# A change to a kernel

A Trainium2 kernel in Tile. Each change is traced through the code before it is run; then its result is given, and at the end why.

## The inputs

From the reference program:

~~~python
kernel_name = 'mk_seq_preln_d1_jaxref_r4_3aadac'
_drawn_inputs = setup_inputs
def setup_inputs(seed: int=0):
    np.random.seed(seed)
    _w = jnp.asarray
    def _L0_attn_setup():
        import jax, jax.numpy as jnp
        import numpy as np
        B, S, D = (4, 256, 512)
        H, G = (16, 2)
        HD = D // H
        def rotate_half(x):
            x1, x2 = (x[..., :x.shape[-1] // 2], x[..., x.shape[-1] // 2:])
            return jnp.concatenate([-x2, x1], axis=-1)
        key = jax.random.key(seed)
        ks = jax.random.split(key, 9)
        scale = 0.02
        return {'x': jax.random.normal(ks[0], (B, S, D), jnp.float32), 'wq': jax.random.normal(ks[1], (D, D), jnp.float32) * scale, 'bq': jnp.zeros((D,), jnp.float32), 'wk': jax.random.normal(ks[2], (D, G * HD), jnp.float32) * scale, 'bk': jnp.zeros((G * HD,), jnp.float32), 'wv': jax.random.normal(ks[3], (D, G * HD), jnp.float32) * scale, 'bv': jnp.zeros((G * HD,), jnp.float32), 'wo': jax.random.normal(ks[4], (D, D), jnp.float32) * scale, 'bo': jnp.zeros((D,), jnp.float32)}
    _L0_attn_in = _L0_attn_setup()
    def _L0_ffn_setup():
        import jax, jax.numpy as jnp
        import numpy as np
        E4M3_MAX = 448.0
        def _quant_e4m3(t):
            amax = jnp.max(jnp.abs(t)).astype(jnp.float32)
            scale = jnp.maximum(amax / E4M3_MAX, 1e-12)
            fp8 = (t.astype(jnp.float32) / scale).astype(jnp.float8_e4m3fn)
            return (fp8, scale)
        def _scaled_mm(a_fp8, b_fp8, sa, sb):
            acc = jnp.matmul(a_fp8.astype(jnp.float32), b_fp8.astype(jnp.float32))
            return (acc * (sa * sb)).astype(jnp.bfloat16)
        key = jax.random.key(seed)
        k1, k2 = jax.random.split(key)
        x = jax.random.normal(k1, (4, 512, 512), dtype=jnp.bfloat16)
        weight = (jax.random.normal(k2, (512, 512), dtype=jnp.bfloat16) * 0.02).astype(jnp.bfloat16)
        return {'x': x, 'weight': weight}
    _L0_ffn_in = _L0_ffn_setup()
    _d = {'L0_attn_x': _L0_attn_in['x'], 'L0_attn_wq': _L0_attn_in['wq'], 'L0_attn_bq': _L0_attn_in['bq'], 'L0_attn_wk': _L0_attn_in['wk'], 'L0_attn_bk': _L0_attn_in['bk'], 'L0_attn_wv': _L0_attn_in['wv'], 'L0_attn_bv': _L0_attn_in['bv'], 'L0_attn_wo': _L0_attn_in['wo'], 'L0_attn_bo': _L0_attn_in['bo'], 'L0_ffn_weight': _L0_ffn_in['weight']}
    _x0 = _d['L0_attn_x']
    _d['L0_attn_x'] = jax.random.normal(jax.random.fold_in(jax.random.key(seed), 1), (2, 2048, 512), dtype=_x0.dtype)
    del _x0
    return _d
def setup_inputs(seed=0):
    import zlib
    import numpy as np
    out = dict(_drawn_inputs(seed))
    spreads = {'L0_attn_bq': (0.0, 0.8),
     'L0_attn_bk': (0.0, 0.8),
     'L0_attn_bv': (0.0, 0.1),
     'L0_attn_bo': (0.0, 0.1)}
    factors = {'L0_attn_wq': 8.0, 'L0_attn_wk': 8.0, 'L0_attn_wv': 8.0}
    for name, (base, spread) in spreads.items():
        noise = np.random.default_rng([zlib.crc32(name.encode()), seed]).standard_normal(out[name].shape)
        drawn = base * np.exp(spread * noise) if base else spread * noise
        out[name] = jnp.asarray(drawn.astype(out[name].dtype))
    for name, factor in factors.items():
        out[name] = (out[name] * factor).astype(out[name].dtype)
    return out
~~~

## The kernel

This version passes the check below.

~~~python
from contextlib import ExitStack
import concourse.bass as bass
import concourse.tile as tile
from concourse import bass_isa, mybir
from concourse._compat import with_exitstack
from concourse.masks import make_identity
F32 = mybir.dt.float32
F32R = mybir.dt.float32r
BF16 = mybir.dt.bfloat16
U32 = mybir.dt.uint32
AF = mybir.ActivationFunctionType
ALU = mybir.AluOpType
AX = mybir.AxisListType
P = 128
HEADS = 16
GROUPS = 2
HD = 32
TB = 512
NT = TB // P
EPS = 1e-5
E4M3_MAX = 448.0
@with_exitstack
def preln_attn_fp8_ffn_kernel(
    ctx: ExitStack,
    tc: tile.TileContext,
    x: bass.AP,
    wq: bass.AP,
    bq: bass.AP,
    wk: bass.AP,
    bk: bass.AP,
    wv: bass.AP,
    bv: bass.AP,
    wo: bass.AP,
    bo: bass.AP,
    w_ffn: bass.AP,
    cos_t: bass.AP,
    sin_t: bass.AP,
    rot_t: bass.AP,
    out: bass.AP,
):
    nc = tc.nc
    B, S, D = x.shape
    NB = S // TB
    NTS = S // P
    NKB = S // TB
    DC = D // P
    NBLK = B * NB
    QUADS = HEADS // 4
    KD = GROUPS * HD
    SCALE = 1.0 / HD
    HB = 256
    HT = HB // P
    HALVES = TB // HB
    ROUND = 4
    ROUNDS = NTS // ROUND
    LEAD = 4
    ON_PE, ON_DVE, OTHER = "PE", "DVE", "other"
    LATER = "later"
    BACK = HB
    const = ctx.enter_context(tc.tile_pool(name="const", bufs=1))
    xpool = ctx.enter_context(tc.tile_pool(name="x", bufs=3))
    keys = ctx.enter_context(tc.tile_pool(name="keys", bufs=1))
    wide = ctx.enter_context(tc.tile_pool(name="wide", bufs=1))
    ppool = ctx.enter_context(tc.tile_pool(name="p", bufs=4))
    papool = ctx.enter_context(tc.tile_pool(name="pa", bufs=5))
    w2 = ctx.enter_context(tc.tile_pool(name="w2", bufs=6))
    cs = ctx.enter_context(tc.tile_pool(name="cs", bufs=1))
    small = ctx.enter_context(tc.tile_pool(name="small", bufs=4))
    dram = ctx.enter_context(tc.tile_pool(name="dram", bufs=1, space=bass.MemoryType.DRAM))
    ps_t = ctx.enter_context(tc.tile_pool(name="ps_t", bufs=1, space=bass.MemoryType.PSUM))
    ps_s = ctx.enter_context(tc.tile_pool(name="ps_s", bufs=1, space=bass.MemoryType.PSUM))
    ps_av = ctx.enter_context(tc.tile_pool(name="ps_av", bufs=1, space=bass.MemoryType.PSUM))
    def t2(name, dtype=F32):
        return w2.tile([P, TB], dtype, tag="w2", name=name)
    spread = [0]
    S_BANKS = 3
    s_next = [0]
    lent = [S_BANKS - 1]
    def s_bank():
        if s_next[0] == lent[0]:
            s_next[0] = (s_next[0] + 1) % S_BANKS
        tag = f"s{s_next[0]}"
        s_next[0] = (s_next[0] + 1) % S_BANKS
        return tag
    def bank(name, dtype=F32):
        shape = [P, TB * 4 // mybir.dt.size(dtype)] if dtype != F32 else [P, TB]
        if attending[0]:
            if lent[0] is None:
                lent[0] = s_next[0]
            return ps_s.tile(shape, dtype, tag=f"s{lent[0]}", name=name)
        if name[:2] in ("pk", "pq"):
            pool, tag = (ps_av, "av") if name[1] == "k" else (ps_s, f"s{S_BANKS - 1}")
            return pool.tile(shape, dtype, tag=tag, name=name)
        spread[0] += 1
        return ps_t.tile(shape, dtype, tag="EO"[spread[0] % 2], name=name)
    def give_back():
        if attending[0]:
            lent[0] = None
    x_in = x.rearrange("b (n t p) d -> (b n) p t d", t=NT, p=P)
    y_out = out.rearrange("b (n t p) d -> (b n) p t d", t=NT, p=P)
    def load_x(n, name):
        t = xpool.tile([P, NT, D], F32, tag="x", name=f"x_{name}_{n}")
        nc.sync.dma_start(t, x_in[n])
        return t
    x_kv = {0: load_x(0, "kv")}
    wkv_sb = const.tile([P, DC, 2 * KD], F32, tag="wkv", name="wkv_sb")
    nc.scalar.dma_start(wkv_sb[:, :, :KD], wk.rearrange("(c p) n -> p c n", p=P))
    nc.scalar.dma_start(wkv_sb[:, :, KD:], wv.rearrange("(c p) n -> p c n", p=P))
    bkv_sb = const.tile([2 * KD, 1], F32, tag="bkv", name="bkv_sb")
    bq_sb = const.tile([P, DC], F32, tag="bq", name="bq_sb")
    with nc.allow_non_contiguous_dma(reason="biases onto partitions"):
        nc.scalar.dma_start(bkv_sb[:KD], bk.rearrange("(p o) -> p o", o=1))
        nc.scalar.dma_start(bkv_sb[KD:], bv.rearrange("(p o) -> p o", o=1))
    rot_sb = const.tile([P, P], F32, tag="rot", name="rot_sb")
    nc.scalar.dma_start(rot_sb, rot_t)
    attending = [False]
    def load_tables(n):
        blk = n % NB
        if attending[0]:
            csb = cs.tile([P, 2, TB], F32, tag="cs", name=f"cs_{n}")
        else:
            csb = papool.tile([P, 2, TB], F32, tag="pa", name=f"cs_{n}")
        nc.sync.dma_start(csb[:, 0, :], cos_t[:, blk * TB : (blk + 1) * TB])
        nc.sync.dma_start(csb[:, 1, :], sin_t[:, blk * TB : (blk + 1) * TB])
        return csb
    tables = {0: load_tables(0)}
    x_kv[1] = load_x(1, "kv")
    wq_sb = const.tile([P, DC, D], F32, tag="wq", name="wq_sb")
    nc.scalar.dma_start(wq_sb, wq.rearrange("(c p) n -> p c n", p=P))
    with nc.allow_non_contiguous_dma(reason="biases onto partitions"):
        nc.scalar.dma_start(bq_sb, bq.rearrange("(c p) -> p c", p=P))
    tables[1] = load_tables(1)
    x_kv[2] = load_x(2, "kv")
    wo_sb = const.tile([P, DC, D], F32, tag="wo", name="wo_sb")
    bo_sb = const.tile([P, D], F32, tag="bo", name="bo_sb")
    ident = const.tile([P, P], F32, tag="ident", name="ident")
    make_identity(nc, ident)
    ident_bf = const.tile([P, P], BF16, tag="ident_bf", name="ident_bf")
    nc.vector.tensor_copy(ident_bf, ident)
    neg_half = const.tile([P, NT], F32, tag="neg_half", name="neg_half")
    nc.gpsimd.memset(neg_half, -0.5)
    ones = const.tile([P, HD], F32, tag="ones", name="ones")
    nc.gpsimd.memset(ones, 1.0)
    sel = const.tile([P, 4, P], F32R, tag="sel", name="sel")
    nc.gpsimd.memset(sel.bitcast(F32), 0.0)
    for j in range(4):
        nc.gpsimd.memset(sel[j * HD : j * HD + 2, j, :].bitcast(F32), -1.0)
    mrow = const.tile([P, HB], F32R, tag="mrow", name="mrow")
    nc.gpsimd.memset(mrow.bitcast(F32), 0.0)
    def layernorm_stats(src, mean, rstd, name, tiles=range(NT)):
        stats = small.tile([P, NT, 6], F32, tag="stats", name=f"stats_{name}")
        mv = small.tile([P, NT, 2], F32, tag="mv", name=f"mv_{name}")
        for i in tiles:
            yield ON_DVE
            nc.vector.bn_stats(stats[:, i, :], src[:, i, :])
            nc.vector.bn_aggr(mv[:, i, :], stats[:, i, :])
        at = slice(tiles[0], tiles[-1] + 1)
        var = small.tile([P, NT], F32, tag="var", name=f"var_{name}")
        nc.vector.tensor_scalar(var[:, at], mv[:, at, 1], EPS, None, ALU.add)
        nc.vector.tensor_copy(mean[:, at], mv[:, at, 0])
        nc.gpsimd.tensor_tensor(rstd[:, at], var[:, at], neg_half[:, at], ALU.pow)
        if attending[0]:
            yield LATER
    def quantized_scale(amax, scale, inv, name):
        across = bank(f"across_{name}")
        nc.tensor.transpose(across[:1, :P], amax, ident)
        whole = small.tile([1, 1], F32, tag="whole", name=f"whole_{name}")
        nc.vector.tensor_reduce(whole, across[:1, :P], AX.X, ALU.max)
        give_back()
        down = bank(f"down_{name}")
        nc.tensor.matmul(down[:, :1], sel[:1, 0, :].bitcast(F32), whole, start=True, stop=True)
        nc.vector.tensor_scalar(scale, down[:, :1], -1.0 / E4M3_MAX, 1e-12, ALU.mult, ALU.max)
        give_back()
        nc.vector.reciprocal(inv, scale)
    def round_e4m3(dst, v, magic):
        nc.vector.tensor_scalar(
            magic.bitcast(U32), v.bitcast(U32), 0x7F800000, None, ALU.bitwise_and
        )
        nc.vector.tensor_scalar(magic, magic, 2.0**-6, 1.5 * 2.0**20, ALU.max, ALU.mult)
        yield ON_DVE
        nc.vector.tensor_tensor(v, v, magic, ALU.add)
        nc.vector.tensor_tensor(dst, v, magic, ALU.subtract)
    def halves(src, rows, name):
        hi = t2(f"hi_{name}", F32R)
        lo = t2(f"lo_{name}", F32R)
        nc.scalar.copy(hi[:rows], src)
        nc.gpsimd.tensor_tensor(lo[:rows], src, hi[:rows].bitcast(F32), ALU.subtract)
        return hi, lo
    mean1 = const.tile([P, NBLK, NT], F32, tag="mean1", name="mean1")
    rstd1 = const.tile([P, NBLK, NT], F32, tag="rstd1", name="rstd1")
    def normalized(n, xt, xnT, name):
        def normalize(i):
            if attending[0]:
                xn = t2(f"xn_{name}_{i}")
            else:
                xn = ppool.tile([P, 2, TB], F32, tag="p", name=f"xn_{name}_{i}")[:, 0, :]
            nc.vector.tensor_scalar(
                xn,
                xt[:, i, :],
                mean1[:, n, i : i + 1],
                rstd1[:, n, i : i + 1],
                ALU.subtract,
                ALU.mult,
            )
            return xn
        for i in range(0, NT, 2):
            xn = {}
            for h in (i, i + 1):
                yield ON_DVE
                xn[h] = normalize(h)
            for h in (i, i + 1):
                yield ON_PE
                tp = bank(f"tp_{name}_{h}")
                for c in range(DC):
                    nc.tensor.transpose(
                        tp[:, c * P : (c + 1) * P], xn[h][:, c * P : (c + 1) * P], ident
                    )
                nc.scalar.copy(
                    xnT[:, :, h * P : (h + 1) * P], tp.rearrange("p (c t) -> p c t", c=DC)
                )
                give_back()
    def product(dst, lhs, rhs, chunks=DC):
        for c in range(chunks):
            yield ON_PE
            nc.tensor.matmul(dst, lhs(c), rhs(c), start=(c == 0), stop=(c == chunks - 1))
    sign = const.tile([P, 1], F32, tag="sign", name="sign")
    nc.vector.tensor_reduce(sign, rot_sb, AX.X, ALU.add)
    nc.vector.tensor_scalar(sign, sign, -1.0, None, ALU.mult)
    def swapped(q, rows, name):
        t = t2(f"sw_{name}")
        half = HD // 2
        for at in range(0, rows, half):
            to = at ^ half
            nc.sync.dma_start(t[to : to + half, :], q[at : at + half, :])
        return t
    def rotate(t, csb, rows):
        nc.vector.scalar_tensor_tensor(
            t[:rows], t[:rows], sign[:rows], csb[:rows, 1, :], ALU.mult, ALU.mult
        )
    def rotated(q, csb, name):
        yield ON_PE
        r = bank(f"r_{name}")
        nc.tensor.matmul(r, rot_sb, q, start=True, stop=True)
        yield ON_DVE
        u = t2(f"u_{name}")
        nc.vector.tensor_tensor(u, r, csb[:, 1, :], ALU.mult)
        return u
    def rope(dst, q, u, rows, csb):
        nc.gpsimd.tensor_tensor(q[:rows], q[:rows], csb[:rows, 0, :], ALU.mult)
        nc.gpsimd.tensor_tensor(dst, u[:rows], q[:rows], ALU.add)
    stacked = {
        what: keys.tile([P, GROUPS, S], F32R, tag=what, name=what) for what in ("kS", "dkS")
    }
    halves_far = {
        (what, b): dram.tile([KD, 2, S], F32, tag=f"{what}_far_{b}", name=f"{what}_far_{b}")
        for what in ("kS", "dkS")
        for b in range(B)
    }
    vX = {}
    kx = const.tile([KD, BACK + TB], F32, tag="kx", name="kx")
    def stack(dst, src):
        for r, part in enumerate(src):
            nc.sync.dma_start(dst(slice(r * HD, (r + 1) * HD)).bitcast(F32), part)
    def fetch_keys(what, b, g):
        far = halves_far[what, b]
        stack(
            lambda rows: stacked[what][rows, g, :],
            [far[g * HD : (g + 1) * HD, h, :] for h in (0, 0, 1, 1)],
        )
    xnT_far = {
        n: dram.tile([P, DC, TB], F32, tag=f"xnT_far_{n}", name=f"xnT_far_{n}")
        for n in range(1, NBLK)
    }
    def load_xnT(n):
        t = xpool.tile([P, DC, TB], F32, tag="x", name=f"xnT_q_{n}")
        nc.sync.dma_start(t, xnT_far[n])
        return t
    def project_kv(n, xt, xnT, csb):
        b, blk = divmod(n, NB)
        yield from layernorm_stats(xt, mean1[:, n, :], rstd1[:, n, :], f"1_{n}")
        yield from normalized(n, xt, xnT, f"kv_{n}")
        if n > 0:
            nc.sync.dma_start(xnT_far[n], xnT)
        if b not in vX:
            vX[b] = wide.tile([P, NTS, GROUPS, HD], F32, tag="vX", name=f"vX_{b}", bufs=2)
        pk = bank(f"pk_{n}")
        yield from product(pk, lambda c: wkv_sb[:, c, :], lambda c: xnT[:, c, :])
        if blk == 0:
            nc.gpsimd.memset(kx[:, :BACK], 0.0)
        else:
            nc.gpsimd.tensor_copy(kx[:, :BACK], kx[:, TB:])
        kv = t2(f"kv_{n}")
        nc.scalar.activation(kv, pk, AF.Identity, bias=bkv_sb)
        give_back()
        if attending[0]:
            u = swapped(kv, KD, f"k_{n}")
        else:
            u = yield from rotated(kv, csb, f"k_{n}")
        yield ON_PE
        tv = bank(f"tv_{n}")
        for i in range(NT):
            nc.tensor.transpose(tv[:, i * P : (i + 1) * P], kv[:, i * P : (i + 1) * P], ident)
        nc.scalar.copy(
            vX[b][:, blk * NT : (blk + 1) * NT, :, :].rearrange("p i g d -> p i (g d)"),
            tv.rearrange("p (i k) -> p i k", i=NT)[:, :, KD:],
        )
        give_back()
        if attending[0]:
            beside.insert(0, Job(stack_keys(n, kv, u, csb), due=step[0] + 2))
        else:
            yield from stack_keys(n, kv, u, csb)
    def stack_keys(n, kv, u, csb):
        b, blk = divmod(n, NB)
        if attending[0]:
            yield ON_DVE
            rotate(u, csb, KD)
        rope(kx[:, BACK:], kv, u, KD, csb)
        cols = slice(blk * TB, (blk + 1) * TB)
        for what in ("kS", "dkS"):
            yield OTHER
            if what == "kS":
                src = kx[:, BACK:]
            else:
                src = t2(f"dk_{n}")[:KD]
                nc.gpsimd.tensor_tensor(src, kx[:, BACK:], kx[:, :TB], ALU.subtract)
            if attending[0]:
                yield LATER
                yield OTHER
            far = halves_far[what, b]
            for h, part in enumerate(halves(src, KD, f"{what}_{n}")):
                nc.sync.dma_start(far[:, h, cols], part[:KD].bitcast(F32))
            if b == 0:
                far = far.rearrange("(g d) h t -> d h g t", g=GROUPS)
                stack(
                    lambda rows: stacked[what][rows, :, cols],
                    [far[:, h, :, cols] for h in (0, 0, 1, 1)],
                )
        keys_done.add(n)
    keys_done = set()
    q_raw = {}
    def project_q(n, xnT, csb):
        q = wide.tile([P, QUADS, TB], F32, tag="q", name=f"q_{n}", bufs=2)
        for m in range(QUADS):
            pq = bank(f"pq_{n}_{m}")
            yield from product(
                pq, lambda c, m=m: wq_sb[:, c, m * P : (m + 1) * P], lambda c: xnT[:, c, :]
            )
            raw = q[:, m, :]
            nc.scalar.activation(raw, pq, AF.Identity, bias=bq_sb[:, m : m + 1])
            give_back()
            if attending[0]:
                u = swapped(raw, P, f"q_{n}_{m}")
                beside.insert(0, Job(turn(n, m, raw, u, csb), due=step[0] + 2))
            else:
                u = yield from rotated(raw, csb, f"q_{n}_{m}")
                rope(raw, raw, u, P, csb)
                q_raw[n, m] = raw
    def turn(n, m, raw, u, csb):
        yield ON_DVE
        rotate(u, csb, P)
        rope(raw, raw, u, P, csb)
        q_raw[n, m] = raw
    quads = [(n, quad) for n in range(NBLK) for quad in range(QUADS)]
    units = [(k, half) for k in range(len(quads)) for half in range(HALVES)]
    qst = {}
    def stack_queries(k):
        n, quad = quads[k]
        hi, lo = halves(q_raw.pop((n, quad)), P, f"q_{n}_{quad}")
        qst[k] = wide.tile([P, 4, TB], F32R, tag="qst", name=f"qst_{k}", bufs=2)
        far = dram.tile([P, 2, TB], F32, tag=f"q_far_{k % 2}", name=f"q_far_{k}")
        for h, part in enumerate((hi, lo)):
            nc.sync.dma_start(far[:, h, :], part.bitcast(F32))
        far = far.rearrange("(j d) h t -> d h j t", j=4)
        stack(lambda rows: qst[k][rows, :, :], [far[:, h, :, :] for h in (0, 1, 0, 1)])
    def batch(k):
        return quads[k][0] // NB
    def group(k):
        return quads[k][1] // (QUADS // GROUPS)
    split = []
    def split_maxima():
        if split:
            mview, mx = split.pop()
            nc.vector.tensor_tensor(
                mview[:, :, :, 1], mx, mview[:, :, :, 0].bitcast(F32), ALU.subtract
            )
    def scores_for_maxima():
        for u, (k, half) in enumerate(units):
            part = small.tile([P, HT, 4, NKB], F32, tag="part", name=f"part_{u}", bufs=3)
            order = [(i, kb) for i in range(HT) for kb in range(NKB)]
            for i, kb in order if u else sorted(order, key=lambda at: at[1]):
                for j in range(4):
                    s = ps_s.tile([P, TB], F32, tag=s_bank(), name=f"s_{u}_{i}_{kb}_{j}")
                    at = (half * HT + i) * P
                    nc.tensor.matmul(
                        s,
                        qst[k][:, j, at : at + P],
                        stacked["kS"][:, group(k), kb * TB : (kb + 1) * TB],
                        start=True,
                        stop=True,
                    )
                    nc.vector.tensor_reduce(part[:, i, j, kb : kb + 1], s, AX.X, ALU.max)
                    if j == 1:
                        split_maxima()
                        yield u
                if (i, kb) == (HT - 1, NKB - 1):
                    mview = mrow.rearrange("p (i j r) -> p i j r", i=HT, j=4)
                    mx = small.tile([P, HT, 4], F32, tag="mx", name=f"mx_{u}")
                    nc.vector.tensor_reduce(mx, part, AX.X, ALU.max)
                    nc.scalar.copy(mview[:, :, :, 0], mx)
                    split.append((mview, mx))
                yield u
    maxima = {}
    def gather_maxima(u):
        split_maxima()
        tp = ps_s.tile([P, TB], F32, tag=s_bank(), name=f"mtp_{u}")
        for i in range(HT):
            nc.tensor.transpose(
                tp[:, i * P : (i + 1) * P], mrow[:, i * P : (i + 1) * P].bitcast(F32), ident
            )
        mT = wide.tile([P, HB], F32R, tag="mT", name=f"mT_{u}")
        nc.scalar.copy(mT, tp[:, :HB])
        maxima[u] = mT
    mean2 = const.tile([P, NBLK, NT], F32, tag="mean2", name="mean2")
    rstd2 = const.tile([P, NBLK, NT], F32, tag="rstd2", name="rstd2")
    amax2 = const.tile([P, NBLK * NT], F32, tag="amax2", name="amax2")
    y_far = [
        dram.tile([P, NT, D], F32, tag=f"y_far_{n}", name=f"y_far_{n}") for n in range(NBLK - 2)
    ]
    y_near = {}
    def add_bias(xt, i):
        nc.gpsimd.tensor_tensor(xt[:, i, :], xt[:, i, :], bo_sb, ALU.add)
    def add_output(n, xt, attn, i, dims=range(DC)):
        po = bank(f"po_{n}_{i}_{dims[0]}")
        yield from product(
            po,
            lambda c: attn[:, dims[c], i * P : (i + 1) * P],
            lambda c: wo_sb[:, dims[c], :],
            len(dims),
        )
        yield ON_DVE
        nc.vector.tensor_tensor(xt[:, i, :], po, xt[:, i, :], ALU.add)
        give_back()
    def second_norm(n, xt, tiles=range(NT)):
        yield from layernorm_stats(
            xt, mean2[:, n, :], rstd2[:, n, :], f"2_{n}_{tiles[0]}", tiles
        )
        ends = small.tile([P, NT, 2], F32, tag="ends", name=f"ends_{n}_{tiles[0]}")
        for i in tiles:
            for e, op in enumerate((ALU.max, ALU.min)):
                yield ON_DVE
                nc.vector.tensor_reduce(ends[:, i, e : e + 1], xt[:, i, :], AX.X, op)
        at = slice(tiles[0], tiles[-1] + 1)
        yield ON_DVE
        for e in range(2):
            end = ends[:, at, e]
            nc.vector.tensor_tensor(end, end, mean2[:, n, at], ALU.subtract)
            nc.vector.tensor_tensor(end, end, rstd2[:, n, at], ALU.mult)
        nc.vector.tensor_reduce(
            amax2[:, n * NT + tiles[0] : n * NT + tiles[-1] + 1],
            ends[:, at, :],
            AX.X,
            ALU.max,
            apply_absolute_value=True,
        )
    def finish_block(n, attn):
        yield OTHER
        xt = x_res.pop(n)
        for i in range(NT):
            add_bias(xt, i)
            yield from add_output(n, xt, attn, i)
        if n < len(y_far):
            nc.sync.dma_start(y_far[n], xt)
        else:
            y_near[n] = xt
        beside.append(Job(ending(second_norm(n, xt), f"res_{n}")))
        if n == NBLK - 2:
            fetch_y(0, xpool, "x")
            fetch_y(1, wide, "xnT")
            fetch_y(2, wide, "q", bufs=2)
            fetch_y(3, wide, "attn", bufs=2)
    def finish_most(n, xt, attn):
        for i in range(NT):
            add_bias(xt, i)
            yield from add_output(n, xt, attn, i, range(DC - 1))
    def finish_rest(n, xt, attn, half):
        tiles = range(half * HT, (half + 1) * HT)
        for i in tiles:
            yield from add_output(n, xt, attn, i, range(DC - 1, DC))
        beside.append(Job(second_norm(n, xt, tiles)))
        y_near[n] = xt
    def fetch_y(n, pool, tag, **more):
        y_near[n] = pool.tile([P, NT, D], F32, tag=tag, name=f"y_{n}", **more)
        nc.sync.dma_start(y_near[n], y_far[n])
    w_scale = const.tile([P, 1], F32, tag="w_scale", name="w_scale")
    wT = const.tile([P, DC, D], BF16, tag="wT", name="wT")
    def prepare_weight(w_all):
        w = [w_all[:, o, :] for o in range(DC)]
        wmax = small.tile([P, DC], F32, tag="wmax", name="wmax")
        for o in range(DC):
            yield ON_DVE
            nc.vector.tensor_reduce(
                wmax[:, o : o + 1], w[o], AX.X, ALU.max, apply_absolute_value=True
            )
        wmax1 = small.tile([P, 1], F32, tag="wmax1", name="wmax1")
        nc.vector.tensor_reduce(wmax1, wmax, AX.X, ALU.max)
        yield LATER
        yield ON_PE
        inv = const.tile([P, 1], F32, tag="winv", name="winv")
        quantized_scale(wmax1, w_scale, inv, "w")
        for o in range(DC):
            yield ON_DVE
            v = t2(f"w_scaled_{o}")
            nc.vector.tensor_scalar(v, w[o], inv, None, ALU.mult)
            magic = t2(f"w_magic_{o}")
            yield from round_e4m3(w[o], v, magic)
            yield ON_PE
            tp = bank(f"wtp_{o}", BF16)[:, :D].rearrange("p (c t) -> p c t", c=DC)
            for c in range(DC):
                nc.tensor.transpose(tp[:, c, :], w[o][:, c * P : (c + 1) * P], ident_bf)
            nc.scalar.copy(wT[:, :, o * P : (o + 1) * P], tp)
            give_back()
    def run(steps):
        for _ in steps:
            pass
    def wide_block(tag, name, bufs=1):
        return wide.tile([P, DC, TB], F32, tag=tag, name=name, bufs=bufs)
    def together(*runs):
        live = list(runs)
        while live:
            for steps, n in list(live):
                for _ in range(n):
                    if next(steps, "end") == "end":
                        live.remove((steps, n))
                        break
    def first(steps, n):
        for _ in range(n):
            if next(steps, "end") == "end":
                return
            yield
    FRONT = 1 + 3 * NT
    MIDDLE = DC + 1
    QUERIES = DC + 2
    scores = scores_for_maxima()
    PART = HT * 2
    with tc.manual_schedule():
        xnT = {
            0: wide_block("xnT", "xnT_kv_0"),
            1: wide_block("attn", "xnT_kv_1", 2),
            2: wide_block("attn", "xnT_kv_2", 2),
        }
        kv = {n: project_kv(n, x_kv[n], xnT[n], tables[n]) for n in (0, 1)}
        q0 = project_q(0, xnT[0], tables[0])
        run(first(kv[0], FRONT))
        together((kv[0], 1), (first(kv[1], FRONT), 2))
        x_kv[3] = load_x(3, "kv")
        kv[2] = project_kv(2, x_kv[2], xnT[2], load_tables(2))
        queries = first(q0, 1 + QUERIES)
        together((kv[1], 1), (queries, 1), (first(kv[2], FRONT), 2))
        assert (0, 0) in q_raw
        stack_queries(0)
        nc.sync.dma_start(wo_sb, wo.rearrange("(c p) n -> p c n", p=P))
        nc.sync.dma_start(bo_sb, bo.partition_broadcast(P))
        queries = first(q0, QUERIES)
        together((kv[2], 1), (queries, 1))
        kv[3] = project_kv(3, x_kv[3], wide_block("q", "xnT_kv_3", 2), load_tables(3))
        together((first(kv[3], FRONT), 2), (first(scores, PART), 1))
        together((first(kv[3], MIDDLE), 1), (first(scores, PART), 1))
        together((kv[3], 1), (first(scores, PART), 1))
        run(first(scores, PART))
        gather_maxima(0)
    attending[0] = True
    class Job:
        def __init__(self, steps, kind=None, due=0):
            self.steps = steps
            self.due = due
            self.kind = kind
            if kind is None:
                self.step()
        def step(self):
            self.kind = next(self.steps, None)
            if self.kind == LATER:
                self.due = step[0] + 1
                self.kind = next(self.steps)
    step = [0]
    queue = [Job(q0, ON_PE)]
    beside = []
    finishing = []
    attn_of = {}
    def fill(kind, pieces=1):
        for _ in range(pieces):
            able = [
                (jobs, job)
                for jobs, some in ((finishing, 1), (queue, 1), (beside, len(beside)))
                for job in jobs[:some]
                if job.kind in (kind, OTHER) and job.due <= step[0]
            ]
            if able:
                jobs, job = able[0]
                job.step()
                if job.kind is None:
                    jobs.remove(job)
    x_res = {}
    x_taken, x_done, x_asked = [], set(), set()
    def advance():
        for jobs in (queue, beside):
            if jobs:
                jobs[0].step()
                if jobs[0].kind is None:
                    jobs.pop(0)
    def take_x(name):
        while len(x_taken) >= 3 and x_taken[-3] not in x_done:
            advance()
        x_taken.append(name)
    def ending(steps, name):
        yield from steps
        x_done.add(name)
    def later(project, n, x, *makes):
        yield OTHER
        made = [make() for make in makes]
        csb = load_tables(n)
        yield from project(n, x, *made, csb)
    def enqueue(u):
        k, half = units[u]
        n, quad = quads[k]
        if half == 0 and quad == 0:
            if NB + n < NBLK:
                m = NB + n
                take_x(f"kv_{m}")
                make = lambda m=m: wide_block("xnT", f"xnT_kv_{m}")
                steps = later(project_kv, m, load_x(m, "kv"), make)
                queue.append(Job(ending(steps, f"kv_{m}")))
            if n + 1 < NBLK:
                take_x(f"q_{n + 1}")
                steps = later(project_q, n + 1, load_xnT(n + 1))
                queue.append(Job(ending(steps, f"q_{n + 1}")))
            if n == NBLK - 2:
                take_x("w")
                w_all = xpool.tile([P, DC, D], BF16, tag="x", name="w_ffn")
                nc.sync.dma_start(w_all, w_ffn.rearrange("(c p) k -> p c k", p=P))
                queue.append(Job(ending(prepare_weight(w_all), "w")))
        soon = len(queue) <= 2 and u % (QUADS * HALVES) > 0 or n == NBLK - 1
        free = len(x_taken) < 3 or x_taken[-3] in x_done
        if n > 0 and n - 1 not in x_asked and soon and (free or len(queue) <= 1):
            x_asked.add(n - 1)
            take_x(f"res_{n - 1}")
            x_res[n - 1] = load_x(n - 1, "res")
            if n == NBLK - 1:
                take_x(f"res_{n}")
                x_res[n] = load_x(n, "res")
        if n == NBLK - 1 and quad == 3 and half == 0:
            for m, what in ((4, "kS"), (5, "dkS")):
                y_near[m] = stacked[what][:, 0, :].bitcast(F32).rearrange(
                    "p (i d) -> p i d", i=NT
                )
                nc.sync.dma_start(y_near[m], y_far[m])
        if half == 0:
            if k + 1 < len(quads) and k + 1 not in qst:
                while quads[k + 1] not in q_raw:
                    advance()
                stack_queries(k + 1)
            b = batch(k)
            if b + 1 < B and n == (b + 1) * NB - 1:
                if quad == 2:
                    while (b + 2) * NB - 1 not in keys_done:
                        advance()
                    fetch_keys("kS", b + 1, 0)
                    fetch_keys("dkS", b + 1, 0)
            if b > 0 and n == b * NB and quad == 0:
                fetch_keys("kS", b, 1)
                fetch_keys("dkS", b, 1)
    def finish_heads(u, avs):
        k, half = units[u]
        n, quad = quads[k]
        both = w2.tile([P, 2, HB], F32, tag="w2", name=f"both_{u}")
        nc.scalar.copy(both, avs)
        for c in range(HB // P):
            yield ON_DVE
            piece = both[:, 1, c * P : (c + 1) * P]
            nc.vector.reciprocal(piece, piece)
        nc.gpsimd.tensor_tensor(
            attn_of[n][:, quad, half * HB : (half + 1) * HB], both[:, 0, :], both[:, 1, :], ALU.mult
        )
        if n == NBLK - 1:
            if quad == QUADS - 2 and half == HALVES - 1:
                queue.append(Job(finish_most(n, x_res[n], attn_of[n])))
            elif quad == QUADS - 1:
                queue.append(Job(finish_rest(n, x_res[n], attn_of[n], half)))
        elif quad == QUADS - 1 and half == HALVES - 1:
            queue.append(Job(finish_block(n, attn_of.pop(n))))
    def columns(u, chunks, probs, sums, avs):
        k, half = units[u]
        for kc, p in zip(chunks, probs):
            for j in range(4):
                nc.tensor.matmul(
                    avs[j * HD : (j + 1) * HD, 0, :],
                    vX[batch(k)][:, kc, group(k), :],
                    p[:, j, :],
                    start=(kc == 0),
                    stop=(kc == NTS - 1),
                    tile_position=(0, j * HD),
                    skip_group_check=True,
                )
        for i, pa in enumerate(sums):
            for j in range(4):
                nc.tensor.matmul(
                    avs[j * HD : (j + 1) * HD, 1, :],
                    ones,
                    pa[:, j, :],
                    start=False,
                    stop=(chunks[-1] == NTS - 1 and i == len(sums) - 1),
                    tile_position=(0, j * HD),
                    skip_group_check=True,
                )
    def add_pair(u, kc, a, b):
        pa = papool.tile([P, 4, HB], F32, tag="pa", name=f"pa_{u}_{kc}")
        nc.gpsimd.tensor_tensor(pa, a, b, ALU.add)
        return pa
    def probabilities(u, T, kc):
        k, half = units[u]
        if kc < 2:
            for j in range(4):
                nc.tensor.matmul(
                    T[:, j, :],
                    sel[:, j, :],
                    maxima[u],
                    start=(j % 2 == 0),
                    stop=True,
                    skip_group_check=True,
                )
        for j in range(0, 4, 2):
            nc.tensor.matmul(
                T[:, j : j + 2, :],
                stacked["dkS"][:, group(k), kc * P : (kc + 1) * P],
                qst[k][:, j : j + 2, half * HB : (half + 1) * HB],
                start=False,
                stop=True,
                skip_group_check=True,
            )
        p = ppool.tile([P, 4, HB], F32, tag="p", name=f"p_{u}_{kc}")
        nc.scalar.activation(p, T, AF.Exp, scale=SCALE)
        return p
    with tc.manual_schedule():
        for _ in range(LEAD):
            next(scores)
        for u, (k, half) in enumerate(units):
            n, quad = quads[k]
            if half == 0 and quad == 0:
                attn_of[n] = wide.tile(
                    [P, QUADS, TB], F32, tag="attn", name=f"attn_{n}", bufs=2
                )
            enqueue(u)
            banks = [
                ps_t.tile([P, 4, HB], F32, tag="EO"[parity], name=f"T_{u}_{parity}")
                for parity in range(2)
            ]
            far_sums = []
            ending_soon = u >= len(units) - 2
            pieces = 2 if ending_soon else 1
            for r in range(ROUNDS):
                chunks = list(range(r * ROUND, (r + 1) * ROUND))
                step[0] += 1
                last = r == ROUNDS - 1
                next(scores, None)
                probs = [probabilities(u, banks[kc % 2], kc) for kc in chunks[:2]]
                pair = add_pair(u, chunks[0], *probs)
                next(scores, None)
                if last and u + 1 < len(units):
                    gather_maxima(u + 1)
                if r > 0:
                    fill(ON_PE, pieces)
                probs.append(probabilities(u, banks[0], chunks[2]))
                next(scores, None)
                probs.append(probabilities(u, banks[1], chunks[3]))
                if ending_soon:
                    fill(ON_DVE)
                if last:
                    sums = [pair, *probs[2:], *far_sums[1:]]
                else:
                    sums = []
                    far_sums.append(add_pair(u, chunks[2], *probs[2:]))
                    nc.gpsimd.dma_start(out=far_sums[r], in_=pair, accum_op=ALU.add)
                if r == 2:
                    nc.gpsimd.dma_start(out=far_sums[1], in_=far_sums[0], accum_op=ALU.add)
                fill(ON_PE, pieces)
                next(scores, None)
                fill(ON_DVE, 2)
                if r == 0:
                    avs = ps_av.tile([P, 2, HB], F32, tag="av", name=f"avs_{u}")
                columns(u, chunks, probs, sums, avs)
            finishing.append(Job(finish_heads(u, avs)))
        attending[0] = False
        for jobs in (finishing, queue, beside):
            while jobs:
                jobs[0].step()
                if jobs[0].kind is None:
                    jobs.pop(0)
    xmax = small.tile([P, 1], F32, tag="xmax", name="xmax")
    nc.vector.tensor_reduce(xmax, amax2, AX.X, ALU.max)
    x_scale = small.tile([P, 1], F32, tag="x_scale", name="x_scale")
    x_inv = small.tile([P, 1], F32, tag="x_inv", name="x_inv")
    quantized_scale(xmax, x_scale, x_inv, "x")
    times = const.tile([P, NBLK, NT], F32, tag="times", name="times")
    nc.vector.tensor_scalar(times, rstd2, x_inv, None, ALU.mult)
    plus = const.tile([P, NBLK, NT], F32, tag="plus", name="plus")
    nc.vector.scalar_tensor_tensor(plus, mean2, -1.0, times, ALU.mult, ALU.mult)
    y_scale = small.tile([P, 1], F32, tag="y_scale", name="y_scale")
    nc.vector.tensor_tensor(y_scale, x_scale, w_scale, ALU.mult)
    rounded = {}
    def round_half(n, half):
        v = ppool.tile([P, 2, D], F32, tag="p", name=f"v8_{n}_{half}")
        magic = wide.tile([P, 2, D], F32, tag="qst", name=f"magic_{n}_{half}", bufs=2)
        xq = papool.tile([P, 2, D], BF16, tag="pa", name=f"xq_{n}_{half}")
        for h in range(2):
            i = 2 * half + h
            nc.scalar.activation(
                v[:, h, :],
                y_near[n][:, i, :],
                AF.Identity,
                bias=plus[:, n, i : i + 1],
                scale=times[:, n, i : i + 1],
            )
        run(round_e4m3(xq, v, magic))
        rounded[n, half] = v, xq
    def transposed(n, i):
        xq = rounded[n, i // 2][1]
        tp = ps_s.tile([P, DC, P], BF16, tag=f"s{i % 2}", name=f"xtp_{n}_{i}")
        for c in range(DC):
            nc.tensor.transpose(tp[:, c, :], xq[:, i % 2, c * P : (c + 1) * P], ident_bf)
        xqT = w2.tile([P, DC, P], BF16, tag="w2", name=f"xqT_{n}_{i}")
        nc.scalar.copy(xqT, tp)
        return xqT
    def multiplied(n, i, xqT):
        v = rounded[n, i // 2][0]
        py = ps_t.tile([P, D], F32, tag="EO"[i % 2], name=f"py_{n}_{i}")
        for c in range(DC):
            nc.tensor.matmul(py, xqT[:, c, :], wT[:, c, :], start=(c == 0), stop=(c == DC - 1))
        y = w2.tile([P, D], BF16, tag="w2", name=f"y_{n}_{i}")
        nc.scalar.activation(y, py, AF.Copy, scale=y_scale)
        nc.vector.tensor_tensor(v[:, i % 2, :], y_near[n][:, i, :], y, ALU.add)
        if i % 2:
            nc.sync.dma_start(y_out[n][:, i - 1 : i + 1, :], v)
    with tc.manual_schedule():
        tiles = [(n, i) for n in range(NBLK) for i in range(NT)]
        AHEAD = 4
        for n, i in tiles[:AHEAD:2]:
            round_half(n, i // 2)
        ready = transposed(0, 0)
        for at, (n, i) in enumerate(tiles):
            if i % 2 == 0 and at + AHEAD < len(tiles):
                m, j = tiles[at + AHEAD]
                round_half(m, j // 2)
            ahead = transposed(*tiles[at + 1]) if at + 1 < len(tiles) else None
            multiplied(n, i, ready)
            ready = ahead
_INS = [
    "L0_attn_x",
    "L0_attn_wq",
    "L0_attn_bq",
    "L0_attn_wk",
    "L0_attn_bk",
    "L0_attn_wv",
    "L0_attn_bv",
    "L0_attn_wo",
    "L0_attn_bo",
    "L0_ffn_weight",
]
_OUTS = [((2, 2048, 512), "float32")]
def _tables(seq):
    import numpy as np
    exponent = np.arange(0, HD, 2, dtype=np.float32) / np.float32(HD)
    inv_freq = np.float32(1.0) / np.power(np.float64(2500), exponent).astype(np.float32)
    freqs = np.outer(inv_freq, np.arange(seq, dtype=np.float32)).astype(np.float32)
    freqs = np.tile(freqs, (P // (HD // 2), 1))
    rot = np.zeros((P, P), np.float32)
    for m in range(P):
        lower = m % HD < HD // 2
        rot[m + HD // 2 if lower else m - HD // 2, m] = -1.0 if lower else 1.0
    return {"cos": np.cos(freqs), "sin": np.sin(freqs), "rot": rot}
def kernel(**inputs):
    import numpy as _np
    import concourse.bacc as _bacc
    import concourse.tile as _tile
    from concourse import mybir as _mybir
    from concourse.bass_utils import run_bass_kernel_spmd as _run
    nc = _bacc.Bacc("TRN2", target_bir_lowering=False, num_devices=1)
    arrays, args = {}, []
    given = {name: inputs[name] for name in _INS}
    given.update(_tables(inputs["L0_attn_x"].shape[1]))
    for name, a in given.items():
        a = _np.ascontiguousarray(a)
        arrays[f"in_{name}_dram"] = a
        args.append(nc.dram_tensor(f"in_{name}_dram", a.shape, _mybir.dt.from_np(a.dtype), kind="ExternalInput").ap())
    for i, (shape, dtype) in enumerate(_OUTS):
        dt = _mybir.dt.from_np(_np.dtype(dtype))
        args.append(nc.dram_tensor(f"out_{i}_dram", shape, dt, kind="ExternalOutput").ap())
    with _tile.TileContext(nc) as tc:
        preln_attn_fp8_ffn_kernel(tc, *args)
    r = _run(nc, [arrays], core_ids=[0])
    return r.results[0]["out_0_dram"]
~~~

## The check

Each version is built for the chip and then run in the instruction-level simulator with its race detector on. The run must end, and the outputs must be finite and agree with the reference within bounds. A version can fail by a data race, a semaphore race, a deadlock, NaN or inf, wrong values, a read of memory that it has not written, or a refusal by the build. The simulator fills memory that was never written with NaN and refuses most reads of bytes that still belong to an earlier tile. Tile gives a tile its slot at its first write; tiles of one tag take their slots in the order in which the code first writes them, while other ready work may be reordered; a deadlock over slots is found when the kernel is built.

## Change 1, to the kernel above

~~~diff
--- before.py
+++ after.py
@@ -62,7 +62,7 @@
     keys = ctx.enter_context(tc.tile_pool(name="keys", bufs=1))
     wide = ctx.enter_context(tc.tile_pool(name="wide", bufs=1))
     ppool = ctx.enter_context(tc.tile_pool(name="p", bufs=4))
-    papool = ctx.enter_context(tc.tile_pool(name="pa", bufs=5))
+    papool = ctx.enter_context(tc.tile_pool(name="pa", bufs=3))
     w2 = ctx.enter_context(tc.tile_pool(name="w2", bufs=6))
     cs = ctx.enter_context(tc.tile_pool(name="cs", bufs=1))
     small = ctx.enter_context(tc.tile_pool(name="small", bufs=4))
@@ -116,7 +116,7 @@
     attending = [False]
     def load_tables(n):
         blk = n % NB
-        if attending[0]:
+        if attending[0] or n == 0:
             csb = cs.tile([P, 2, TB], F32, tag="cs", name=f"cs_{n}")
         else:
             csb = papool.tile([P, 2, TB], F32, tag="pa", name=f"cs_{n}")
@@ -132,7 +132,6 @@
     tables[1] = load_tables(1)
     x_kv[2] = load_x(2, "kv")
     wo_sb = const.tile([P, DC, D], F32, tag="wo", name="wo_sb")
-    bo_sb = const.tile([P, D], F32, tag="bo", name="bo_sb")
     ident = const.tile([P, P], F32, tag="ident", name="ident")
     make_identity(nc, ident)
     ident_bf = const.tile([P, P], BF16, tag="ident_bf", name="ident_bf")
@@ -427,8 +426,9 @@
         dram.tile([P, NT, D], F32, tag=f"y_far_{n}", name=f"y_far_{n}") for n in range(NBLK - 2)
     ]
     y_near = {}
-    def add_bias(xt, i):
-        nc.gpsimd.tensor_tensor(xt[:, i, :], xt[:, i, :], bo_sb, ALU.add)
+    def add_bias(xt):
+        rows = bo.partition_broadcast(P).unsqueeze(1).broadcast_to([P, NT, D])
+        nc.gpsimd.dma_start(out=xt, in_=rows, accum_op=ALU.add)
     def add_output(n, xt, attn, i, dims=range(DC)):
         po = bank(f"po_{n}_{i}_{dims[0]}")
         yield from product(
@@ -465,8 +465,9 @@
     def finish_block(n, attn):
         yield OTHER
         xt = x_res.pop(n)
+        add_bias(xt)
+        yield LATER
         for i in range(NT):
-            add_bias(xt, i)
             yield from add_output(n, xt, attn, i)
         if n < len(y_far):
             nc.sync.dma_start(y_far[n], xt)
@@ -479,8 +480,9 @@
             fetch_y(2, wide, "q", bufs=2)
             fetch_y(3, wide, "attn", bufs=2)
     def finish_most(n, xt, attn):
+        add_bias(xt)
+        yield LATER
         for i in range(NT):
-            add_bias(xt, i)
             yield from add_output(n, xt, attn, i, range(DC - 1))
     def finish_rest(n, xt, attn, half):
         tiles = range(half * HT, (half + 1) * HT)
@@ -559,7 +561,6 @@
         assert (0, 0) in q_raw
         stack_queries(0)
         nc.sync.dma_start(wo_sb, wo.rearrange("(c p) n -> p c n", p=P))
-        nc.sync.dma_start(bo_sb, bo.partition_broadcast(P))
         queries = first(q0, QUERIES)
         together((kv[2], 1), (queries, 1))
         kv[3] = project_kv(3, x_kv[3], wide_block("q", "xnT_kv_3", 2), load_tables(3))
@@ -582,6 +583,7 @@
                 self.due = step[0] + 1
                 self.kind = next(self.steps)
     step = [0]
+    NEVER = 10**9
     queue = [Job(q0, ON_PE)]
     beside = []
     finishing = []
@@ -591,7 +593,7 @@
             able = [
                 (jobs, job)
                 for jobs, some in ((finishing, 1), (queue, 1), (beside, len(beside)))
-                for job in jobs[:some]
+                for job in [job for job in jobs if job.due < NEVER][:some]
                 if job.kind in (kind, OTHER) and job.due <= step[0]
             ]
             if able:
@@ -599,14 +601,15 @@
                 job.step()
                 if job.kind is None:
                     jobs.remove(job)
+    without_x = {}
     x_res = {}
     x_taken, x_done, x_asked = [], set(), set()
     def advance():
         for jobs in (queue, beside):
-            if jobs:
-                jobs[0].step()
-                if jobs[0].kind is None:
-                    jobs.pop(0)
+            for job in [job for job in jobs if job.due < NEVER][:1]:
+                job.step()
+                if job.kind is None:
+                    jobs.remove(job)
     def take_x(name):
         while len(x_taken) >= 3 and x_taken[-3] not in x_done:
             advance()
@@ -644,6 +647,8 @@
             x_asked.add(n - 1)
             take_x(f"res_{n - 1}")
             x_res[n - 1] = load_x(n - 1, "res")
+            if n - 1 in without_x:
+                without_x.pop(n - 1).due = 0
             if n == NBLK - 1:
                 take_x(f"res_{n}")
                 x_res[n] = load_x(n, "res")
@@ -668,11 +673,10 @@
             if b > 0 and n == b * NB and quad == 0:
                 fetch_keys("kS", b, 1)
                 fetch_keys("dkS", b, 1)
-    def finish_heads(u, avs):
+    def finish_heads(u, both, sums):
         k, half = units[u]
         n, quad = quads[k]
-        both = w2.tile([P, 2, HB], F32, tag="w2", name=f"both_{u}")
-        nc.scalar.copy(both, avs)
+        nc.scalar.copy(both[:, 1, :], sums)
         for c in range(HB // P):
             yield ON_DVE
             piece = both[:, 1, c * P : (c + 1) * P]
@@ -686,13 +690,17 @@
             elif quad == QUADS - 1:
                 queue.append(Job(finish_rest(n, x_res[n], attn_of[n], half)))
         elif quad == QUADS - 1 and half == HALVES - 1:
-            queue.append(Job(finish_block(n, attn_of.pop(n))))
-    def columns(u, chunks, probs, sums, avs):
+            job = Job(finish_block(n, attn_of.pop(n)))
+            if n not in x_res:
+                job.due = NEVER
+                without_x[n] = job
+            queue.append(job)
+    def columns(u, chunks, probs, av):
         k, half = units[u]
         for kc, p in zip(chunks, probs):
             for j in range(4):
                 nc.tensor.matmul(
-                    avs[j * HD : (j + 1) * HD, 0, :],
+                    av[j * HD : (j + 1) * HD, :],
                     vX[batch(k)][:, kc, group(k), :],
                     p[:, j, :],
                     start=(kc == 0),
@@ -700,19 +708,27 @@
                     tile_position=(0, j * HD),
                     skip_group_check=True,
                 )
-        for i, pa in enumerate(sums):
+    def sum_up(dst, parts, start, stop):
+        for i, part in enumerate(parts):
             for j in range(4):
                 nc.tensor.matmul(
-                    avs[j * HD : (j + 1) * HD, 1, :],
+                    dst[j * HD : (j + 1) * HD, :],
                     ones,
-                    pa[:, j, :],
-                    start=False,
-                    stop=(chunks[-1] == NTS - 1 and i == len(sums) - 1),
+                    part[:, j, :],
+                    start=start and i == 0,
+                    stop=stop and i == len(parts) - 1,
                     tile_position=(0, j * HD),
                     skip_group_check=True,
                 )
     def add_pair(u, kc, a, b):
-        pa = papool.tile([P, 4, HB], F32, tag="pa", name=f"pa_{u}_{kc}")
+        far = kc % ROUND == 2
+        pa = papool.tile(
+            [P, 4, HB],
+            F32,
+            tag="pa" if far else "pair",
+            name=f"pa_{u}_{kc}",
+            bufs=3 if far else 2,
+        )
         nc.gpsimd.tensor_tensor(pa, a, b, ALU.add)
         return pa
     def probabilities(u, T, kc):
@@ -754,6 +770,7 @@
                 for parity in range(2)
             ]
             far_sums = []
+            whole = u == len(units) - 1
             ending_soon = u >= len(units) - 2
             pieces = 2 if ending_soon else 1
             for r in range(ROUNDS):
@@ -773,10 +790,7 @@
                 probs.append(probabilities(u, banks[1], chunks[3]))
                 if ending_soon:
                     fill(ON_DVE)
-                if last:
-                    sums = [pair, *probs[2:], *far_sums[1:]]
-                else:
-                    sums = []
+                if not (last and whole):
                     far_sums.append(add_pair(u, chunks[2], *probs[2:]))
                     nc.gpsimd.dma_start(out=far_sums[r], in_=pair, accum_op=ALU.add)
                 if r == 2:
@@ -786,8 +800,18 @@
                 fill(ON_DVE, 2)
                 if r == 0:
                     avs = ps_av.tile([P, 2, HB], F32, tag="av", name=f"avs_{u}")
-                columns(u, chunks, probs, sums, avs)
-            finishing.append(Job(finish_heads(u, avs)))
+                columns(u, chunks, probs, avs[:, 0, :])
+                if u > 0 and r == 0:
+                    sum_up(avs[:, 1, :], far_before[1:3], False, False)
+                elif u > 0 and r == 1:
+                    sum_up(avs[:, 1, :], far_before[3:], False, True)
+                    finishing.append(Job(finish_heads(u - 1, both, avs[:, 1, :])))
+            both = w2.tile([P, 2, HB], F32, tag="both", name=f"both_{u}", bufs=1)
+            nc.scalar.copy(both[:, 0, :], avs[:, 0, :])
+            far_before = far_sums
+        sums = ps_s.tile([P, TB], F32, tag=s_bank(), name="sums_last")[:, :HB]
+        sum_up(sums, [pair, *probs[2:], *far_sums[1:]], True, True)
+        finishing.append(Job(finish_heads(u, both, sums)))
         attending[0] = False
         for jobs in (finishing, queue, beside):
             while jobs:
~~~

### Trace

1. The diff in order.
 - `pa` goes from 5 to 3 buffers; the table of block 0 moves to tag `cs`.
 - `bo_sb` and its load go; `add_bias` becomes one accumulating DMA over `[P, NT, D]`, followed by `yield LATER`.
 - `NEVER`, `without_x`: a job lacking its x is skipped by `fill` and `advance`.
 - `finish_heads` takes `both` and a sums view; `both` gets its own tag with one buffer.
 - `columns` loses the sums; `sum_up` adds them in the next unit's `avs[:, 1, :]`, or in an `s` bank for the last unit.
 - `add_pair` uses tag `pair` (2) or `pa` (3); round 3 now also makes a far sum, except in unit 63.

2. Space per partition. Before: `pa` 5 × 4096 = 20480 bytes and `bo_sb` 2048. After: `pa` 12288, `pair` 8192, `both` 2048. Both sum to 22528, and `cs` already existed. PSUM keeps `EO` 4 banks, `s0..s2` 3, `av` 1. Neither total grows.

3. Does PSUM half 1 start from clean bits? `columns` has `start=(kc == 0)` on each 32-partition group. The Trainium skill's PSUM page says the first matmul of a group clears bits over the whole 2 KiB bank and the quadrants written. The four j cover all quadrants. `sum_up(..., far_before[1:3], False, False)` comes after columns 0..3 of round 0, so its first matmul overwrites and the rest add. Round 1 adds `far_before[3:]`. No later `start` touches that bank. Columns of half 0 never address half 1. The clearing precedes the sums on the in-order PE.

4. Which sums enter? Unit u: far0..far3 each receive their `pair` by DMA, and round 2 adds far0 into far1. `[1:3]` is far1, far2 and `[3:]` is far3: all 16 chunks once. Unit 63: far0..far2 exist, and the tail takes `pair`, `probs[2:]`, far1, far2, so chunks 12..15 come directly. Complete in both forms.

5. Can three `pa` slots deadlock? Unit u leaves far1, far2, far3 live. Unit u+1's far0 is a GpSimd add issued mid-round 0, needing far1's slot; that slot frees after `sum_up` at the end of the round. GpSimd stalls until PE arrives. Does PE, before that point, need GpSimd work issued after the stalled add? `columns` needs the four `p`, written by ScalarE; the `p` slots were freed by the previous round. Scores need `qst` and DVE reductions. The PE pieces from `fill` use data whose GpSimd producers sit behind `LATER` or in earlier rounds: `rstd` from `pow` is an example. `stack_keys` in that window copies `src` produced a step earlier. `avs` needs `both`'s ScalarE copy, already issued. So PE reaches `sum_up` and the add proceeds.

6. Remaining slots. Far1 of unit u+1 takes far2's slot, read at round 0. Far2 takes far3's, whose reader is round 1. Far3 takes far0's, freed by the round 2 DMA. `pair` with 2 buffers is freed by its accumulating DMA. In the final stage, `xq` has halves h, h+1, h+2 live; the fourth is first written after both tiles of half 0 were transposed. Before attention `cs_1`, `cs_2`, `cs_3` fill the three slots exactly.

7. `cs_0` is read by `turn(0, m)` during attention, while `kv_4`'s `load_tables` may be written in the code before `turn(0, 3)`. The load then waits on Sync for that rotate and rope. The swapped halves were sent on Sync before it. Would a DVE entry ahead of the rotate need a Sync DMA behind the load? The stats of `kv_4` read x loaded at `enqueue`. The rotate is due two steps later, and scores reading a newly stacked `qst[k + 1]` start nearly a whole unit after the stacking. No cycle is found. The already present order `kv_4` then `q_1`, with `stack_keys` still due, forms the same relation with one `cs` slot.

8. `both` has one slot. `both_{u-1}` is written at the end of unit u-1, gets half 1 at the end of round 1, and is read by two `ON_DVE` steps. `finishing` has first claim on `fill(ON_DVE, 2)` in round 2, so the multiply is issued there; `both_u` follows after round 3. The argument `both` is bound at the call, before rebinding. ScalarE reading half 1 against PE writing half 0 is a same-bank pair that Tile serializes.

9. Job order. `finish_block(n-1)` is appended in round 2 of unit 8n, behind the projections. `x_res[n-1]` is asked for at u > 8n, or at u = 56 for block 6. Could releasing a `NEVER` job put it ahead of one halfway through a lent bank? It stands last in the queue; with `[q, finish_block]` or less the load is asked for, and `due = 0` keeps it last. New jobs arrive only at the next block. The release comes straight after the load, so `x_res.pop` finds it.

10. The tail bank. In unit 63 the pieces run: `finish_most` tile 1 ends in round 1, tile 2 in round 2, tile 3 in round 3, then the first add of `finish_rest` also completes in round 3. Its next `po` holds the lent bank unwritten; `s_bank()` skips the lent index. `sums_last` begins with `start` in each quadrant and is copied by `finish_heads`. No half-finished tile shares its bank.

11. `add_bias`: issued from GpSimd, which the skill's DMA page requires for accumulation. The source in DRAM repeats, which that page permits; the destination names each element once. Tile orders it after the x load and before `add_output`. Bias is added once per block: in `finish_block` or `finish_most`, not in `finish_rest`. The spelling `unsqueeze(1).broadcast_to` yields `[P, NT, D]`; its definition is not printed.

12. `attn_{n+1}` is first written in round 2 of unit 8(n+1)+1, two rounds later than before, which offsets the later creation of `finish_block`.

13. Forecast: no fault survives. The riskiest access is the far0 add in round 0, which waits for `sum_up(avs[:, 1, :], far_before[1:3], False, False)`; that line has no dependence on the waiting add. Residual risk lies in queue timing around it. A pass is expected.

Verdict before the run: it passes the check (chance of passing: 80 in 100).

### Result

The version passed the check. It also gave the right result on a Trainium2 chip.

## Why change 1 passed

A near version deadlocked:

~~~text
DeadlockException: Deadlock detected!
Tile pa_0_10_911 (needed by I-912, InstTensorTensor from kernel.py::732) is waiting for a slot of tag 'pa' of pool 'pa' (bufs=3); all of that tag's slots are held by cs_0_104, pa_0_2_773, pa_0_6_837.
Tile p_0_14_973 (needed by I-974, InstActivation from kernel.py::756) is waiting for a slot of tag 'p' of pool 'p' (bufs=4); all of that tag's slots are held by p_0_10_899, p_0_11_909, p_0_12_951, p_0_13_955.
If the tiles on a line above must be live at the same time, raise bufs= for their tag or give some of them another tag.
  line 920, in kernel: with _tile.TileContext(nc) as tc:
~~~

From that version to this one:

~~~diff
--- before.py
+++ after.py
@@ -117,5 +117,5 @@
     def load_tables(n):
         blk = n % NB
-        if attending[0]:
+        if attending[0] or n == 0:
             csb = cs.tile([P, 2, TB], F32, tag="cs", name=f"cs_{n}")
         else:
~~~

The riskiest place is unit 0, round 2, with `pa` down to three slots. Far0 (`pa_0_2`) and far1 (`pa_0_6`) are live there, and far2 (`pa_0_10`) needs the third slot. Far0's last reader is the DMA `out=far_sums[1], in_=far_sums[0]`, issued after far2's `add_pair`, so no slot can come from far0 in time.

The table of block 0 outlives the prologue. Only quads 0 and 1 of `q0` are projected there. Quads 2 and 3 run after `attending[0] = True`, through `turn`, whose `rotate` and `rope` read `csb`. The line `if attending[0] or n == 0:` puts that table in tag `cs`, which leaves three `pa` slots for the sums.

The near version lacks `or n == 0`. Its message names exactly `cs_0_104, pa_0_2_773, pa_0_6_837` as holders when `pa_0_10_911` asks. The add waits for cs_0's release, and cs_0's remaining readers stand behind it: `turn(0, 2)` is created in round 2 of unit 0 with `due=step[0] + 2`, so it is issued in unit 1 at the earliest, and its `rope` runs on GpSimd behind the stalled add. The `p` line follows: `p_0_10` and `p_0_11` are the inputs of the stalled add, so `p_0_14` gets no slot.

The rule, one slot per live tile of a tag, comes from the message. In later units far0 to far3 each find a slot freed by `sum_up` or the round 2 DMA.

The trace in hindsight. The forecast was right. Steps 5 and 6 decided it with the slot rotation for a later unit, and step 7 noticed that `turn(0, m)` reads `cs_0` during attention. No step counted unit 0 with cs_0 in `pa`, so the protecting condition was never tied to far2.

Step 9, "With `[q, finish_block]` or less the load is asked for": a queue of two also needs `free`. Step 10, "the first add of `finish_rest` also completes in round 3": the last DVE piece there finds that job at `ON_PE`, its matmul not issued. Finish_most's last `give_back()` has cleared the lent bank, so "skips the lent index" fails too.

The pass settles the doubts on queue timing and on the broadcast source in step 11.

To carry over. When a pool tag loses buffers, count its slots in the first unit as well as the steady state, including tiles from an earlier phase whose last readers are deferred into the loop.
